# A change to a kernel

A Trainium2 kernel in raw Bass. Each change is traced through the code before it is run; then its result is given, and at the end why.

## The inputs

From the reference program:

~~~python
kernel_name = 'mk_seq_postln_d2_jaxref_r4_341c7e'
~~~

The reference program's inputs, by name, type and shape:

~~~text
L0_attn_x: float32 [4, 512, 512]
L0_attn_qk_w: float32 [512, 512]
L0_attn_vg_w: float32 [1024, 512]
L0_attn_o_w: float32 [512, 512]
L0_attn_a_w: float32 [16, 512]
L0_attn_b_w: float32 [16, 512]
L0_attn_b_bias: float32 [16]
L0_attn_beta_bias: float32 [16]
L0_attn_A_log: float32 [16]
L0_attn_dt_bias: float32 [16]
L0_attn_q_conv_w: float32 [256, 1, 4]
L0_attn_k_conv_w: float32 [256, 1, 4]
L0_attn_v_conv_w: float32 [512, 1, 4]
L0_ffn_gate_weight: float32 [8, 512]
L0_ffn_gate_up_weights: float32 [8, 704, 512]
L0_ffn_down_weights: float32 [8, 512, 352]
L0_ffn_shared_gate_up: float32 [1408, 512]
L0_ffn_shared_down: float32 [512, 704]
L1_attn_in_proj_w: float32 [2048, 512]
L1_attn_conv_w: float32 [1024, 4]
L1_attn_conv_b: float32 [1024]
L1_attn_x_proj_w: float32 [160, 1024]
L1_attn_dt_proj_w: float32 [1024, 128]
L1_attn_dt_proj_b: float32 [1024]
L1_attn_A_log: float32 [1024, 16]
L1_attn_D: float32 [1024]
L1_attn_out_proj_w: float32 [512, 1024]
L1_ffn_W_up: float32 [2048, 512]
L1_ffn_W_gate: float32 [2048, 512]
L1_ffn_W_down: float32 [512, 2048]
~~~

## The kernel

This version passes the check below. Parts that the changes do not touch are left out, as marked.

~~~python
from contextlib import ExitStack
import numpy as np
import concourse.bass as bass
from concourse import mybir
F32 = mybir.dt.float32
F32R = mybir.dt.float32r
BF16 = mybir.dt.bfloat16
U32 = mybir.dt.uint32
ALU = mybir.AluOpType
ACT = mybir.ActivationFunctionType
AX_X = mybir.AxisListType.X
ds = bass.ds
P = 128
B, T, D = 4, 512, 512
# ... lines 15 to 35 left out
DI, NS, DTR = 1024, 16, 128
NDT = DI // P
# ... lines 38 to 43 left out
class Chain:
    def __init__(self, eng, sem, base=0):
        self.eng, self.sem, self.base, self.n = eng, sem, base, 0
    def link(self, ins):
        self.n += 1
        ins.then_inc(self.sem, 1)
        self.eng.wait_ge(self.sem, self.base + self.n)
def build(nc, a, out):
    ctx = ExitStack()
    with ctx:
# ... lines 54 to 90 left out
        def view(at, size, pat=None, **kw):
            v = ar[:, at:at + size]
            return v.rearrange(pat, **kw) if pat else v
# ... lines 94 to 132 left out
        c0 = [0]
        def const(n):
            c0[0] += n
            return cst[:, c0[0] - n:c0[0]]
        ident = const(P)
# ... lines 138 to 150 left out
        mamd = const(NDT)
        malog = const(NDT * NS).rearrange("p (c n) -> p c n", c=NDT)
# ... lines 153 to 155 left out
        dtb2 = sb("dtb2", [P, NDT])
        negA2 = sb("negA2", [P, NDT * NS])
# ... lines 158 to 161 left out
        psum = ctx.enter_context(nc.psum_tensor("psum", [P, 8, 512], F32))
# ... lines 163 to 169 left out
        t_scr = scratch("t_scr", (P, TL * T))
        names = """consts xload wload conv_mm first_ok conv_ok qs_ok g_mm g_free g_out vt_out ab_mm gt_mm gt_a gt_d
        gt_row sq_ok nrm_mm std_ok rinv_ok bc_mm bc_used ab_used dch ach pch ini kx_ok g1_mm g_ev m_out
        m_in t_out t_in v_in pt_ok kx2_ok qx_ok tx_ok ax_ok kt_mm kdx_ok ks_mm r_ok tr_mm vn_ok st_mm
# ... lines 174 to 180 stand in the diff
        names += [f"o_out{b}" for b in range(B)] + ["ol_in0", "ol_in1"]
        s = {n: sem(n) for n in names}
        base = {}
        def renew(new, old, at):
            s[new], base[new] = s[old], at
        def wait(eng, name, n):
            eng.wait_ge(s[name], base[name] + n)
# ... lines 188 to 238 left out
        xpw = view(8192, NDT * (DTR + 2 * NS), "p (k m) -> p k m", k=NDT)
        dtw = view(9472, DI)
        cw = view(10496, 2048, "p (s w) -> p s w", s=2)
        xdt = view(12544, 512)
        bcs = view(13056, 512)
        xs = view(13568, 8192, "p (s c t) -> p s c t", s=2, c=NDT)
        dt = view(21760, 8192, "p (s c t) -> p s c t", s=2, c=NDT)
# ... lines 246 to 251 stand in the diff
        tgu = [view(at, 4096, "p (c w m) -> p c w m", c=4, w=2) for at in GU_AT]
        tdn = [view(at, 4096, "p (c m) -> p c m", c=8) for at in DN_AT]
        tg = view(8192, 2048, "p (c m) -> p c m", c=4)
        ts = view(10240, 1024, "p (s t) -> p s t", s=2)
        tu = view(11264, 1024, "p (s t) -> p s t", s=2)
        ta = view(12288, 1024, "p (s t) -> p s t", s=2)
        bc_scr = scratch("bc_scr", (B, 2 * NS, T))
        def attn_post_sync(sp):
# ... lines 260 to 262 left out
            for b in range(B):
# ... lines 264 to 266 left out
                if b >= 2:
                    sp.wait_ge(s["y_mm"], b - 1)
# ... lines 269 to 277 left out
        def ln_act(act, q):
            square_act(act, q)
            root_act(act, q)
        def square_act(act, q):
            act.wait_ge(s["ln_c"], q + 1)
            nc.scalar.activation(lnsq, x[:, :, (q % B) * T:(q % B + 1) * T], ACT.Square).then_inc(s["ln_sq"], 1)
        def root_act(act, q):
            act.wait_ge(s["ln_var"], q + 1)
            nc.scalar.activation(lnstd, psum[:, 7], ACT.Sqrt, bias=epsc[:, 1:2]).then_inc(s["ln_std"], 1)
        def ln_dve(dve, q):
            center_dve(dve, q)
            scale_dve(dve, q)
        def center_dve(dve, q):
            v = nc.vector
            xb = x[:, :, (q % B) * T:(q % B + 1) * T]
            dve.wait_ge(s["ln_mean"], q + 1)
            v.tensor_tensor(xb, xb, psum[:, 7].unsqueeze(1).broadcast_to([P, KT, T]), ALU.subtract).then_inc(s["ln_c"], 1)
        def scale_dve(dve, q):
            root_inverse_dve(dve, q)
            apply_scale_dve(dve, q)
# ... lines 298 to 336 left out
        def moe_sync(sp):
            def shared(n):
# ... lines 339 to 341 left out
                elif n >= back:
                    sp.wait_ge(s["f_gs"], n - back + 1)
# ... lines 344 to 383 left out
            shared(NA)
            shared(NA + 1)
            store(NBLK - 1)
# ... lines 387 to 395 stand in the diff
        NORM_AT = (3, 4, 6, 7, 8)
        def norm_in(b, c, step):
            if b == 0:
# ... lines 399 to 403 left out
        UN = 4 * NS
        def unit(i):
            return 2 * (i // NS), i % NS
        RING = 6
        bc_in = [(s["bc_in0"], 0), (s["bc_in1"], 0)] + [(s[f"f_gin{u}"], 16 * B * SC // 4) for u in range(4)]
        def wait_bc(eng, k):
# ... lines 410 to 419 stand in the diff
            if kind == "z":
                return (36, 39, 42, 43)[i] if b == B - 1 else 8 + 12 * b + i
            return (37, 38, 40, 41)[i] if b == B - 2 else 16 + 12 * b - 8 * (b == B - 1) + i
        def gu1_part(c):
            return a["gu1"][:, 1024 * c:1024 * c + 1024].rearrange("p (w m) -> p w m", w=2)
        def scan_sync(sp):
# ... lines 426 to 433 left out
            def store_bc(b):
                sp.wait_ge(s["xd_ok"], 2 * b + (2 if b else 1))
                sp.dma_start(bc_scr[b], bcs[0:2 * NS]).then_inc(s["bc_out"], 16)
                sp.wait_ge(s["bc_out"], 16 * (b + 1))
            def fill_bc(k):
                if k >= RING:
                    wait_product(sp, k - RING)
                rows = bc_scr[k // UN].rearrange("(w n) t -> n w t", w=2)[unit(k % UN)[1]]
# ... lines 442 to 447 left out
            for b in range(B):
                for i in range(UN):
                    it = i // 4 if i % 4 == 0 else UN
# ... lines 451 to 454 left out
                    if b == B - 1:
                        if it in (3, 9, 13, 14):
                            load("z", b, (3, 9, 13, 14).index(it))
                        if it in (4, 7, 10, 11):
                            load("out", b - 1, (4, 7, 10, 11).index(it))
                        if it in (6, 7, 8, 9):
                            c = it - 6
                            if c == 0:
                                sp.wait_ge(s["z_ok"], NDT * b)
                            sp.dma_start(tgu[0][:, c], gu1_part(c)).then_inc(s["tg_in0"], 16)
                    elif b and it in (7, 8, 9, 11):
                        load("out", b - 1, (7, 8, 9, 11).index(it))
# ... lines 467 to 470 left out
                    if it == 15 and b == B - 1:
                        sp.wait_ge(s["y_mm"], 2 * B + b)
# ... lines 473 to 496 left out
        def moe_pool(pool):
# ... lines 498 to 514 left out
            def add_rows(b):
                for t in range(4):
                    i = 4 * b + t
                    wait(pool, "cm_a", 2 * i + 2)
                    nc.gpsimd.tensor_tensor(ytk[:, t], ytk[:, t], G[b][:, t, 1], ALU.add).then_inc(s["cm_ok"], 1)
# ... lines 520 to 528 left out
        def scan_pool(pool):
            def times_b(b, i):
                k, (j, n) = UN * b + i, unit(i)
                if i % 32 == 0:
                    pool.wait_ge(s["du_ok"], 2 * b + i // 32 + 1)
                wait_bc(pool, k)
                pool.wait_ge(s["red_mm"], k + 1)
                nc.gpsimd.tensor_tensor(dB[:, k % 4], du[:, j:j + 2],
                                        BC[:, k % RING, 0].unsqueeze(1).broadcast_to([P, 2, T]),
                                        ALU.mult).then_inc(s["db_ok"], 1)
            def times_c(k):
                pool.wait_ge(s["sc"], 4 + 2 * k + 2)
# ... lines 541 to 553 stand in the diff
                for u in range(2):
                    n = 2 * h + u
                    pool.wait_ge(s["t_s"], n + 2)
                    pool.wait_ge(s["t_up"], n + 2)
                    pool.wait_ge(s["tl_ok"], n + 1)
                    nc.gpsimd.tensor_tensor(ta[:, u], ts[:, u], tu[:, u], ALU.mult).then_inc(s["t_act"], 1)
        def route_exp(act, b):
            act.wait_ge(s["rt_d"], b + 1)
            nc.scalar.activation(r_e, r_e, ACT.Exp).then_inc(s["rt_a"], 1)
        def moe_act(act):
            cp = nc.scalar.copy
            def silu(n):
                act.wait_ge(s["f_g"], n + 1)
                if n >= 2:
                    act.wait_ge(s["f_act"], n - 1)
                nc.scalar.activation(hs[pair(n)], psum[:, 4], ACT.Silu).then_inc(s["f_s"], 1)
            def round_h(n):
# ... lines 571 to 573 left out
                cp(hah[pair(n)], ha[pair(n)]).then_inc(s["f_hh"], 1)
# ... lines 575 to 583 left out
            def hi(k, j):
# ... lines 585 to 591 left out
                p, c0, c1 = piece[j]
                cp(whi[u][0:p, c0:c1], wraw[u][0:p, c0:c1]).then_inc(s["wh_ok"], 1)
# ... lines 594 to 614 left out
            def scale_rows(i):
# ... lines 616 to 619 left out
                for w, o in ((0, ytk[:, t]), (1, G[b][:, t, 1])):
                    nc.scalar.activation(o, G[b][:, t, w], ACT.Identity, scale=wtop[:, w, i:i + 1]).then_inc(s["cm_a"], 1)
# ... lines 622 to 636 left out
            for h in range(NH):
                nx = h // 2 + 1
# ... lines 639 to 641 left out
                if nx < NBLK:
                    hi(nx, 2 * (h % 2))
# ... lines 644 to 647 left out
                if nx < NBLK:
                    hi(nx, 2 * (h % 2) + 1)
# ... lines 650 to 653 left out
            for n in range(NA, NS2):
                silu(n)
                round_h(n)
                b, part = norm_of(n)
                if part == 0:
                    square_act(act, B + b)
                if part == 1:
                    root_act(act, B + b)
# ... lines 662 to 665 left out
        def scan_act(act):
            act.sem_inc(s["dt_ok"], 2)
            ch = Chain(act, s["ach2"])
            ch.link(nc.scalar.activation(negA2[:], malog.rearrange("p c n -> p (c n)"), ACT.Exp))
            ch.link(nc.scalar.mul(negA2[:], negA2[:], -1.0))
            ch.link(nc.scalar.mul(dtb2[:], mamc[:, :, 5], 2.0))
            def first_tap(b, c):
                act.wait_ge(s["c_mm"], NDT * b + c + 1)
                if b and c < 2:
                    act.wait_ge(s["sp_f"], 2 * b)
                if c >= 2:
                    act.wait_ge(s["c_sil"], NDT * b + c - 1)
                nc.scalar.activation(cacc[:, c % 2], psum[:, 4 + c % 2], ACT.Identity, scale=mamc[:, c, 3:4],
                                     bias=mamc[:, c, 4:5]).then_inc(s["c_first"], 1)
            def silu(b, c):
                act.wait_ge(s["c_ok"], 2 + NDT * b + c + 1)
                if b >= 2:
                    act.wait_ge(s["z_ok"], NDT * (b - 2) + c + 1)
                nc.scalar.activation(xs[:, b % 2, c], cacc[:, c % 2], ACT.Silu).then_inc(s["c_sil"], 1)
            def bc_out(b):
                act.wait_ge(s["xp_mm"], 2 * b + (2 if b else 1))
                if b:
                    act.wait_ge(s["bc_out"], 16 * b)
                nc.scalar.copy(bcs[0:2 * NS], psum[0:2 * NS, 5]).then_inc(s["xd_ok"], 1)
# ... lines 690 to 722 stand in the diff
                act.wait_ge(s["red_mm"], 4 + UN * b + NS * (pair + 1))
                for i in range(2):
                    nc.scalar.copy(dt[:, b % 2, 2 * pair + i], psum[:, i]).then_inc(s["ys_ok"], 1)
            for c in range(NDT + 1):
                if c < NDT:
                    first_tap(0, c)
                if c:
                    silu(0, c - 1)
                if c == 3:
                    square_act(act, 2 * B - 1)
                if c == 6:
# ... lines 734 to 788 stand in the diff
                act.dma_start(to[part].rearrange("p c m -> p (c m)" if t == "dn" else "p c w m -> p (c w m)"),
                              a[name][:, 4096 * part:4096 * part + 4096]).then_inc(s[f"{done}{part}"], 16)
        def weight_sums_act(act):
# ... lines 792 to 801 left out
            for j in range(12):
                act.wait_ge(s[f"ab_in{j % 3}"], 16 * (j // 3 + 1))
                nc.scalar.activation(absw[j % 3], absw[j % 3], ACT.Abs, accum_out=tsc[:, j:j + 1]).then_inc(s["ab_ok"], 1)
# ... lines 805 to 807 left out
        def ternary_act(act):
            act.sem_inc(s["t_s"], 1)
            act.sem_inc(s["t_up"], 1)
            def silu(n):
                act.wait_ge(s["t_act"], n + 1)
                act.wait_ge(s["t_g"], n + 1)
                nc.scalar.activation(ts[:, n % 2], psum[:, GT_BANK[n % 2]], ACT.Silu, scale=tsc[:, 15:16]).then_inc(s["t_s"], 1)
            def up(n):
                act.wait_ge(s["t_u"], n + 1)
                nc.scalar.activation(tu[:, n % 2], psum[:, 5], ACT.Identity, scale=tsc[:, 16:17]).then_inc(s["t_up"], 1)
# ... lines 818 to 824 left out
            act.wait_ge(s["z_ok"], NDT * B)
# ... lines 826 to 828 left out
            for b in range(B):
                for c in range(NC1):
                    n = NC1 * b + c
                    silu(n)
# ... lines 833 to 835 left out
                    if q is not None:
                        square_act(act, q)
                    up(n)
                    q = norm_in(b, c, 3)
                    if q is not None:
                        root_act(act, q)
# ... lines 842 to 852 left out
            for i in range(2):
                half = slice(256 * i, 256 * i + 256)
                act.wait_ge(s["ln_var"], q + 1 + i)
                nc.scalar.activation(lnstd[:, half], psum[:, 7 - i, 0:256], ACT.Sqrt, bias=epsc[:, 1:2]).then_inc(s["ln_std"], 1)
        def route_dve(dve, b, ch):
# ... lines 858 to 869 left out
            v.tensor_tensor(both[:, tb], hot[:, 0, tb], hot[:, 1, tb], ALU.add).then_inc(s["mk_ok"], 1)
# ... lines 871 to 907 left out
        def residual_only(dve, q):
            xb = x[:, :, (q % B) * T:(q % B + 1) * T]
            dve.wait_ge(s["y_mm"], q + 1)
            nc.vector.tensor_tensor(xb, xb, psum[:, 0:4], ALU.add).then_inc(s["x_ok"], 1)
        def moe_dve(dve, ch):
            v = nc.vector
            def split_gu(n):
# ... lines 915 to 918 left out
                v.tensor_copy(guh[pair(n)], gu[slot(n)]).then_inc(s["f_gh"], 1)
                dve.wait_ge(s["f_gh"], n + 1)
                v.tensor_tensor(gul[pair(n)], gu[slot(n)], guh[pair(n)].bitcast(F32), ALU.subtract).then_inc(s["f_gs"], 1)
            def split_dn(n):
# ... lines 923 to 926 left out
                v.tensor_copy(dnh[pair(n)], dn[slot(n)]).then_inc(s["f_dh"], 1)
                dve.wait_ge(s["f_dh"], n + 1)
                v.tensor_tensor(dnl[pair(n)], dn[slot(n)], dnh[pair(n)].bitcast(F32), ALU.subtract).then_inc(s["f_ds"], 1)
            def gate_times_up(n):
# ... lines 931 to 934 left out
                v.tensor_tensor(ha[pair(n)], hs[pair(n)], psum[:, 5], ALU.mult).then_inc(s["f_act"], 1)
            def rest(n):
# ... lines 937 to 939 left out
                v.tensor_tensor(hal[pair(n)], ha[pair(n)], hah[pair(n)].bitcast(F32), ALU.subtract).then_inc(s["f_hl"], 1)
# ... lines 941 to 943 left out
            def add_shared(b):
# ... lines 945 to 948 left out
                v.tensor_tensor(xb, xb, psum[:, 0:4], ALU.add).then_inc(s["sx_ok" if b < B - 1 else "x_ok"], 1)
            def lo(k, j):
                u = k % 2
                wait(dve, "wh_ok", 4 * k + j + 1)
                p, c0, c1 = piece[j]
# ... lines 954 to 972 left out
            def add_routed(i):
# ... lines 974 to 979 left out
                v.tensor_tensor(xt, xt, psum[:, 6].rearrange("p (k m) -> p k m", k=KT), ALU.add).then_inc(s["x_ok"] if last else s["cx_ok"], 1)
# ... lines 981 to 1000 left out
            for h in range(NH):
                nx = h // 2 + 1
# ... lines 1003 to 1007 left out
                if nx < NBLK:
                    lo(nx, 2 * (h % 2))
                    lo(nx, 2 * (h % 2) + 1)
# ... lines 1011 to 1014 left out
            for n in range(NA, NS2):
# ... lines 1016 to 1028 left out
                if part == 0:
                    center_dve(dve, B + b)
                if part == 1:
                    scale_dve(dve, B + b)
# ... lines 1033 to 1035 left out
        def residual_dve(dve, q):
            xb = x[:, :, (q % B) * T:(q % B + 1) * T]
            dve.wait_ge(s["y_mm"], q + 1)
            nc.vector.tensor_tensor(xb, xb, psum[:, 0:4], ALU.add).then_inc(s["x_ok"], 1)
            dve.wait_ge(s["x_ok"], q + 1)
            ln_dve(dve, q)
        def residual_tile(dve, b, m):
            xb = x[:, m, b * T:(b + 1) * T]
            if m < 3:
                dve.wait_ge(s["out_mm"], 3 * b + m + 1)
            else:
                dve.wait_ge(s["y_mm"], 2 * B + b + 1)
            bank = OUT_BANK if b < B - 1 else LAST_BANK[m]
            nc.vector.tensor_tensor(xb, xb, psum[:, bank], ALU.add).then_inc(s["res_ok" if m < 3 else "x_ok"], 1)
        def scan_dve(dve):
# ... lines 1051 to 1053 left out
            dve.sem_inc(s["sc"], 4)
            def conv(b, c):
                dve.wait_ge(s["c_first"], NDT * b + c + 1)
                o, ps = cacc[:, c % 2], psum[:, 4 + c % 2]
                for j in (1, 2, 3):
                    ins = v.scalar_tensor_tensor(out=o[:, j:], in0=ps[:, 0:T - j], scalar=mamc[:, c, 3 - j:4 - j],
                                                 in1=o[:, j:], op0=ALU.mult, op1=ALU.add)
# ... lines 1061 to 1076 stand in the diff
                v.tensor_tensor(du[:, 4 * h:4 * h + 4], dt[:, b % 2, 4 * h:4 * h + 4], xs[:, b % 2, 4 * h:4 * h + 4],
                                ALU.mult).then_inc(s["du_ok"], 1)
            def scan(k, t):
# ... lines 1080 to 1087 stand in the diff
                dve.wait_ge(s["sc"], 4 + 2 * k + 2)
# ... lines 1089 to 1099 stand in the diff
                conv(0, c)
                if c == 2:
                    center_dve(dve, 2 * B - 1)
# ... lines 1103 to 1149 stand in the diff
            v = nc.vector
            dve.wait_ge(s["sum_mm"], 1)
            mean = tsc[:, 12:15]
            ch.link(v.tensor_reduce(mean, psum[:, 7, 0:12].rearrange("p (w h) -> p w h", h=4), AX_X, ALU.add))
            ch.link(v.tensor_scalar(mean, mean, D / (F1 * D), EPS_T, ALU.mult, ALU.add))
# ... lines 1155 to 1157 left out
        def ternary_dve(dve):
# ... lines 1159 to 1181 left out
            def residual(b):
                q = 3 * B + b
                xb = x[:, :, b * T:(b + 1) * T]
                dve.wait_ge(s["y_mm"], q + 1)
                v.scalar_tensor_tensor(out=xb, in0=psum[:, 0:4], scalar=tsc[:, 17:18], in1=xb, op0=ALU.mult,
                                       op1=ALU.add).then_inc(s["x_ok"], 1)
# ... lines 1188 to 1191 left out
            residual_tile(dve, B - 1, 0)
            quantise(0, 1)
            residual_tile(dve, B - 1, 1)
            quantise(1, 1)
            residual_tile(dve, B - 1, 2)
            quantise(2, 0)
            residual_tile(dve, B - 1, 3)
# ... lines 1199 to 1223 left out
            for m in range(KT):
                xb = x[:, m, q % B * T:q % B * T + T]
                dve.wait_ge(s["y_mm"], 4 * B + m)
                v.scalar_tensor_tensor(out=xb, in0=psum[:, m], scalar=tsc[:, 17:18], in1=xb, op0=ALU.mult,
                                       op1=ALU.add).then_inc(s["x_ok"], 1)
# ... lines 1229 to 1247 left out
        G_BANK, U_BANK = (4, 0), (5, 1)
        NA = 2 * SC
        NS2 = B * SC
        def pair(n):
# ... lines 1252 to 1262 left out
        def moe_pe(pe):
            mm, tr = nc.tensor.matmul, nc.tensor.transpose
            def gate_or_up(n, w):
                b, done = n // SC, ("f_g", "f_u")[w]
                if w == 0:
                    pe.wait_ge(s["xl_ok"], b + 1)
                    pe.wait_ge(s["f_gh"], n + 1)
                    pe.wait_ge(s["f_gs"], n + 1)
# ... lines 1271 to 1329 left out
            def gate_or_up_b(h, w):
                u = h // 2 % 2
                bank, free, done = ((G_BANK, "bs_ok", "bg_mm"), (U_BANK, "ba_ok", "bu_mm"))[w]
# ... lines 1333 to 1424 left out
            pe.sem_inc(s["y_mm"], B)
        def scan_pe(pe):
            mm = nc.tensor.matmul
            pe.wait_ge(s["xw_in"], 32)
            def proj(kind, b, c, bank, done):
                n = slot_of(kind, b, c // 2)
                pe.wait_ge(s[f"cw_in{n % 2}"], 16 * (n // 2 + 1))
                for k in range(KT):
                    at = ((c % 2) * KT + k) * P
                    ins = mm(psum[:, bank], cw[:, n % 2, at:at + P], x[:, k, b * T:(b + 1) * T], start=(k == 0), stop=(k == KT - 1))
# ... lines 1435 to 1438 left out
            def x_tile(b, c):
                if b:
                    if c < 2:
                        pe.wait_ge(s["dt_ok"], 2 + NDT * b)
                        if b >= 2:
                            pe.wait_ge(s["z_ok"], NDT * (b - 1))
                else:
                    pe.wait_ge(s["ln_done"], B + 1)
                pe.wait_ge(s["c_ok"], NDT * b + c + 1)
                pe.wait_ge(s["ln_done"], B + b + 1)
                proj("x", b, c, 4 + c % 2, "c_mm")
            def bc_part(b, h):
                if h == 0:
                    pe.wait_ge(s["c_sil"], NDT * (b + 1))
                for k in range(4 * h, 4 * h + 4):
                    ins = mm(psum[0:2 * NS, 5], xpw[:, k, DTR:], xs[:, b % 2, k], start=(k == 0), stop=(k == NDT - 1))
                if h:
                    ins.then_inc(s["xp_mm"], 1)
            def xdt_part(b, h):
                if h == 0:
                    pe.wait_ge(s["c_sil"], NDT * (b + 1))
                for k in range(4 * h, 4 * h + 4):
                    ins = mm(psum[:, 4], xpw[:, k, 0:DTR], xs[:, b % 2, k], start=(k == 0), stop=(k == NDT - 1))
                if h:
                    ins.then_inc(s["xp_mm"], 1)
            def dt_tiles(b, c0):
                pe.wait_ge(s["xd_ok"], 2 * b + 2)
                pe.wait_ge(s["c_ok"], 2 + NDT * (b + 1))
                for c in (c0, c0 + 1):
                    pe.wait_ge(s["dt_ok"], NDT * b + c + 1)
                    mm(psum[:, 4 + c % 2], dtw[:, c * P:(c + 1) * P], xdt, start=True, stop=True).then_inc(s["dt_mm"], 1)
            def sums(b, i):
# ... lines 1471 to 1479 stand in the diff
                    pe.wait_ge(s["dt_ok"], 2 + NDT * min(b + 2, B))
                else:
                    pe.wait_ge(s["z_ok"], NDT * b + c - 1)
                proj("z", b, c, 4 + c % 2, "z_mm")
            def output_last(m):
                b, n = B - 1, slot_of("out", B - 1, m)
                pe.wait_ge(s[f"cw_in{n % 2}"], 16 * (n // 2 + 1))
                if m == 0:
                    pe.wait_ge(s["z_ok"], NDT * b + NDT - 2)
                if m == 2:
                    pe.wait_ge(s["ys_ok"], NDT * B)
                for k in range(NDT):
                    if m == 0 and k == NDT - 2:
                        pe.wait_ge(s["z_ok"], NDT * B)
# ... lines 1494 to 1496 left out
                pe.drain().then_inc(s["out_mm" if m < 3 else "y_mm"], 1)
            def output(b, m, h):
                n = slot_of("out", b, m)
                if h == 0:
                    pe.wait_ge(s["z_ok"], NDT * (b + 1))
# ... lines 1502 to 1504 left out
                    if m:
                        pe.wait_ge(s["res_ok"], 3 * b + m)
# ... lines 1507 to 1509 left out
                if h:
                    ins.then_inc(s["cw_used"], 1)
                    pe.drain().then_inc(s["out_mm" if m < 3 else "y_mm"], 1)
            for c in range(NDT):
                x_tile(0, c)
# ... lines 1515 to 1519 left out
            for part in (bc_part, xdt_part):
                part(0, 0)
                part(0, 1)
            for c in range(0, NDT, 2):
                dt_tiles(0, c)
            for b in range(B):
                nx = b + 1 if b + 1 < B else None
                out_at = OUT_AT if nx else OUT_LAST
                for i in range(UN):
                    sums(b, i)
                    if b:
                        if i % 2 and i < 2 * NDT:
                            z_tile(b - 1, i // 2)
                        if i in out_at:
                            o = out_at.index(i)
                            output(b - 1, o // 2, o % 2)
                    if b == B - 1 and i in Z_LAST:
                        z_tile(b, Z_LAST.index(i))
                    if b >= 2:
                        if i == 15:
                            mean_pe(pe, 2 * B + b - 2)
# ... lines 1541 to 1554 stand in the diff
            mm = nc.tensor.matmul
            for b in range(B):
                def down(c):
                    pe.wait_ge(s["tl_ok"], NC1 * b + c + 3)
# ... lines 1559 to 1567 left out
                def down_last(cs):
                    for c in cs:
                        pe.wait_ge(s["tl_ok"], NC1 * b + c + 3)
                    for m in range(KT):
# ... lines 1572 to 1575 left out
                        pe.drain().then_inc(s["y_mm"], 1)
                for c in range(NC1):
# ... lines 1578 to 1580 left out
                    for w, bank in ((0, GT_BANK[c % 2]), (1, 5)):
# ... lines 1582 to 1585 left out
                        for k in range(KT):
# ... lines 1587 to 1589 left out
                            mm(psum[:, bank], wt, txh[:, k], start=(k == 0), stop=False)
                            ins = mm(psum[:, bank], wt, txl[:, k], start=False, stop=(k == KT - 1))
# ... lines 1592 to 1600 left out
                if b + 1 < B:
                    down(NC1 - 2)
                    down(NC1 - 1)
                    pe.drain().then_inc(s["y_mm"], 1)
# ... lines 1605 to 1708 left out
        def _(act):
# ... lines 1710 to 1718 left out
            for b in range(B):
                for c in range(NQKV + 1):
                    if c < NQKV:
# ... lines 1722 to 1724 left out
                        nc.scalar.activation(acc[:, c % 2], psum[:, 4 + c % 4], ACT.Identity,
                                             scale=convw[:, c, 3:4]).then_inc(s["first_ok"], 1)
# ... lines 1727 to 1732 left out
                    if c == 4:
# ... lines 1734 to 1742 left out
                        nc.scalar.activation(gt[1], gt[1], ACT.Exp, scale=-1.0).then_inc(s["gt_a"], 1)
# ... lines 1744 to 1746 left out
                    if c == 6:
# ... lines 1748 to 1750 left out
                        nc.scalar.activation(tmpA[0:64, 3], psum[0:64, 0], ACT.Sqrt, bias=epsc[0:64, 0:1]).then_inc(s["std_ok"], 1)
                    if c == 7:
                        act.wait_ge(s["gt_d"], 2 * b + 2)
                        nc.scalar.activation(rows[0:H, 0], gt[0], ACT.Exp, scale=negA[:]).then_inc(s["gt_row"], 1)
# ... lines 1755 to 1780 left out
            def o_root(b):
                if b:
                    act.wait_ge(s["on2"], 4 * b)
                for j in range(4):
                    act.wait_ge(s["ms_mm"], 4 * b + j + 1)
                    nc.scalar.activation(ostd[:, j], psum[:, 4 + j % 2], ACT.Sqrt, bias=epsc[:, 2:3]).then_inc(s["ostd_ok"], 1)
# ... lines 1787 to 1801 left out
        def _(dve):
# ... lines 1803 to 1813 left out
            for b in range(B):
                for c in range(NQKV):
# ... lines 1816 to 1824 left out
                    if c == 5:
                        dve.wait_ge(s["gt_a"], 2 * b + 1)
                        v.tensor_scalar(gt[2], gt[1], 1.0, None, ALU.add).then_inc(s["gt_d"], 1)
# ... lines 1828 to 1830 left out
                    if c == 6:
                        dve.wait_ge(s["gt_a"], 2 * b + 2)
                        ch.link(v.tensor_tensor(gt[3], gt[3], gt[1], ALU.subtract))
                        v.scalar_tensor_tensor(out=gt[0], in0=gt[0], scalar=0.0, in1=gt[3], op0=ALU.max,
                                               op1=ALU.add).then_inc(s["gt_d"], 1)
# ... lines 1836 to 1896 left out
            with dve.Fori(0, NCH // 2) as half:
                for u in range(2):
# ... lines 1899 to 1908 left out
                    v.tensor_tensor(R[:, u], R[:, u], V[:, :, ds(i, 1), :].rearrange("p l o v -> p l (o v)"), ALU.add).then_inc(s["r_ok"], 1)
# ... lines 1910 to 1915 left out
                    v.tensor_tensor(S[:, 1 - u], S[:, 1 - u], psum[:, 7, 0:256].rearrange("p (l v) -> p l v", l=TL),
                                    ALU.add).then_inc(s["s_ok"], 1)
# ... lines 1918 to 1941 left out
        def _(pe):
# ... lines 1943 to 1949 left out
            pe.sem_inc(s["red_mm"], 4)
# ... lines 1951 to 2085 left out
            for b in range(B):
# ... lines 2087 to 2095 left out
                ins.then_inc(s["y_mm"], 1)
# ... lines 2097 to 2105 left out
def kernel(**inp):
# ... lines 2107 to 2132 left out
    conv = np.concatenate([g["L0_attn_q_conv_w"], g["L0_attn_k_conv_w"], g["L0_attn_v_conv_w"]])[:, 0]
# ... lines 2134 to 2139 left out
    mamd = g["L1_attn_D"].reshape(NDT, P).T
# ... lines 2141 to 2154 left out
    gate = np.zeros((rows_all, D), f)
# ... lines 2156 to 2193 left out
~~~

## The check

Each version is built for the chip and then run in the instruction-level simulator with its race detector on. The run must end, and the outputs must be finite and agree with the reference within bounds. A version can fail by a data race, a semaphore race, a deadlock, NaN or inf, wrong values, a read of memory that it has not written, or a refusal by the build. The simulator fills memory that was never written with NaN and refuses most reads of bytes that still belong to an earlier tile.

## Change 1, to the kernel above

~~~diff
--- before.py
+++ after.py
@@ -174,7 +174,7 @@
         s_ok o_mm o_ok osq_ok ostd_ok og_ok ms_mm kst_ok kst_mm xl_in on2 orv y_mm x_ok zr_out rl_out mk_ok sc_out gt_in0 gt_in1 ln_mean ln_c
         ln_c2 ln_sq ln_var ln_std ln_done out_done dvx lg_mm rt_d rt_a f_du f_g f_u
         f_s f_act xw_in cw_used c_mm c_first c_ok c_sil xp_mm xd_ok bc_out dt_mm dt_ok
-        sp_a sp_d sp_f du_ok out_mm res_ok da_ok db_ok sc hc_ok hp_ok red_mm ys_ok y_ok z_mm z_ok f_gh f_gs
+        sp_a sp_d sp_f du_ok out_mm res_ok da_ok db_ok sc hc_ok hp_ok red_mm ys_ok dg_ok z_mm z_ok f_gh f_gs
         f_dh f_ds f_hh f_hl xh_ok xl_ok th_ok tl_ok ab_ok sum_mm sc_ok tq_ok t_g t_u t_s
         t_up t_act t_dn ach2 dch2 dch3 ab_in0 ab_in1 ab_in2""".split()
         names += [f"f_gin{i}" for i in range(4)] + [f"f_din{i}" for i in range(4)] + ["cw_in0", "cw_in1"] + [f"bc_in{q}" for q in range(2)]
@@ -246,6 +246,7 @@
         du = view(29952, 4096, "p (c t) -> p c t", c=NDT)
         BC = view(34048, 6144, "p (r w t) -> p r w t", r=6, w=2)
         dB = view(40192, 4096, "p (s j t) -> p s j t", s=4, j=2)
+        dgl = view(46336, 512, "p (s t m) -> p s t m", s=2, t=2)
         cacc = view(44288, 1024, "p (s t) -> p s t", s=2)
         spu = view(44288, 2048)
         spe = tmpA[:].rearrange("p c t -> p (c t)")
@@ -387,9 +388,11 @@
             for n in range(NA + 2, NS2):
                 shared(n)
         OUT_BANK = 7
-        OUT_AT = (31, 33, 36, 38, 42, 44, 47, 49)
-        OUT_LAST = (31, 33, 36, 38, 43, 45, 48, 50)
-        RES_AT = (35, 40, 46, 52)
+        X_AT = 16
+        OUT_AT = (32, 34, 41, 42, 45, 46, 49, 50)
+        RES_AT = (36, 44, 48, 52)
+        OUT_LAST = (31, 33, 38, 39, 45, 46, 49, 50)
+        RES_LAST = (36, 42, 48, 54)
         LAST_BANK = (2, 3, 0, 1)
         Z_LAST = (20, 22, 40, 42, 54, 56, 59, 61)
         Z_GATE = (24, 26, 44, 46, 58, 60)
@@ -410,10 +413,7 @@
             landed, base = bc_in[k % RING]
             eng.wait_ge(landed, base + 16 * (k // RING + 1))
         def wait_product(eng, k):
-            if k % 2:
-                eng.wait_ge(s["hp_ok"], k // 2 + 1)
-            else:
-                eng.wait_ge(s["hc_ok"], k // 2 + 1)
+            eng.wait_ge(s["hc_ok" if k % 2 else "hp_ok"], k // 2 + 1)
         def slot_of(kind, b, i):
             if kind == "x":
                 return (12 * b - 12 if b >= 2 else 4 * b) + i
@@ -541,13 +541,14 @@
                 nc.gpsimd.tensor_tensor(dB[:, k % 4], dB[:, k % 4],
                                         BC[:, k % RING, 1].unsqueeze(1).broadcast_to([P, 2, T]),
                                         ALU.mult).then_inc(s["hp_ok"], 1)
-            for b in range(B):
-                for i in range(UN):
-                    times_b(b, i)
-                    k = UN * b + i
-                    if i % 2 and k >= 3:
-                        times_c(k - 2)
-            times_c(UN * B - 1)
+            times_b(0, 0)
+            times_b(0, 1)
+            for k in range(0, UN * B, 2):
+                if k + 2 < UN * B:
+                    times_b((k + 2) // UN, (k + 2) % UN)
+                times_c(k)
+                if k + 2 < UN * B:
+                    times_b((k + 3) // UN, (k + 3) % UN)
         def ternary_pool(pool):
             pool.sem_inc(s["t_act"], 2)
             with pool.Fori(0, B * NC1 // 2) as h:
@@ -690,33 +691,54 @@
             def xdt_out(b):
                 act.wait_ge(s["xp_mm"], 2 * b + (1 if b else 2))
                 nc.scalar.copy(xdt, psum[:, 4]).then_inc(s["xd_ok"], 1)
+            def dt_parts(b, c0):
+                if b and c0 == 0:
+                    act.wait_ge(s["db_ok"], UN * (b - 1) + UN // 2)
+                    act.wait_ge(s["sp_f"], 2 * b)
+                for c in (c0, c0 + 1):
+                    act.wait_ge(s["dt_mm"], NDT * b + c + 1)
+                    nc.scalar.activation(spe[:, c * T:(c + 1) * T], psum[:, 4 + c % 2], ACT.Abs, bias=dtb2[:, c:c + 1])
+                    nc.scalar.activation(du[:, c], psum[:, 4 + c % 2], ACT.Relu, bias=dtb2[:, c:c + 1]).then_inc(s["dt_ok"], 1)
             def dt_in(b, c0):
                 for c in (c0, c0 + 1):
                     act.wait_ge(s["dt_mm"], NDT * b + c + 1)
-                    if b >= 2 and c == 0:
+                    if b >= 2 and c0 == 4:
                         act.wait_ge(s["y_mm"], 2 * B + b - 1)
                     nc.scalar.activation(dt[:, b % 2, c], psum[:, 4 + c % 2], ACT.Identity, bias=dtb2[:, c:c + 1]).then_inc(s["dt_ok"], 1)
+            def abs_half(b):
+                z = dt[:, b % 2, 4:8].rearrange("p c t -> p (c t)")
+                act.wait_ge(s["dt_ok"], 2 + NDT * (b + 1))
+                act.wait_ge(s["sp_f"], 2 * b + 1)
+                ch.link(nc.scalar.activation(spe, z, ACT.Abs))
+                ch.link(nc.scalar.activation(z, z, ACT.Relu))
             def exp_half(b, h):
-                act.wait_ge(s["dt_ok"], 2 + NDT * b + 4 * h + 4)
-                if b or h:
-                    act.wait_ge(s["sp_f"], 2 * b + h)
-                ch.link(nc.scalar.activation(spe, dt[:, b % 2, 4 * h:4 * h + 4].rearrange("p c t -> p (c t)"), ACT.Abs))
-                nc.scalar.activation(spe, spe, ACT.Exp, scale=-1.0).then_inc(s["sp_a"], 1)
+                if h == 0:
+                    act.wait_ge(s["dt_ok"], 2 + NDT * b + 4)
+                    act.wait_ge(s["c_sil"], NDT * (b + 1))
+                ch.link(nc.scalar.activation(spe, spe, ACT.Exp, scale=-1.0))
+                nc.scalar.activation(spu, spe, ACT.Identity, bias=1.0).then_inc(s["sp_a"], 1)
             def log_half(b, h):
                 act.wait_ge(s["sp_d"], 2 * b + h + 1)
                 nc.scalar.activation(spu, spu, ACT.Ln).then_inc(s["sp_a"], 1)
+            def skip_diag(b, pair):
+                q = 4 * b + pair
+                if q >= 2:
+                    act.wait_ge(s["red_mm"], 4 + NS * (q - 1))
+                for t in range(2):
+                    c = 2 * pair + t
+                    nc.scalar.activation(dgl[:, q % 2, t], ident, ACT.Identity, scale=mamd[:, c:c + 1]).then_inc(s["dg_ok"], 1)
             def decay(b, i, t):
                 k, (j, n) = UN * b + i, unit(i)
                 if i % 32 == 0 and t == 0:
                     act.wait_ge(s["sp_f"], 2 * b + i // 32 + 1)
                 if k % 2 == 0:
+                    bank = 6
+                    if k or t:
+                        act.wait_ge(s["sc"], 4 + (2 * k + 1 if t else 2 * (k - 2) + 2))
+                else:
                     bank = 2 + t
-                    if k and t == 0:
+                    if k > 1 and t == 0:
                         act.wait_ge(s["hc_ok"], k // 2)
-                else:
-                    bank = 6
-                    if k >= 2 or t:
-                        act.wait_ge(s["sc"], 4 + (2 * k + 1 if t else 2 * (k - 2) + 2))
                 at = (j + t) * NS + n
                 nc.scalar.activation(psum[:, bank], dt[:, b % 2, j + t], ACT.Exp, scale=negA2[:, at:at + 1]).then_inc(s["da_ok"], 1)
             def sums_out(b, pair):
@@ -734,55 +756,66 @@
                     root_act(act, 2 * B - 1)
             bc_out(0)
             xdt_out(0)
-            for h in range(2):
-                dt_in(0, 4 * h)
-                dt_in(0, 4 * h + 2)
-                exp_half(0, h)
-                log_half(0, h)
+            dt_parts(0, 0)
+            dt_parts(0, 2)
+            exp_half(0, 0)
+            dt_in(0, 4)
+            dt_in(0, 6)
+            skip_diag(0, 0)
+            log_half(0, 0)
+            abs_half(0)
+            exp_half(0, 1)
+            log_half(0, 1)
+            decay(0, 0, 0)
             for b in range(B):
                 nx = b + 1 if b + 1 < B else None
                 for i0 in range(0, UN, 2):
-                    decay(b, i0, 0)
                     decay(b, i0, 1)
                     decay(b, i0 + 1, 0)
-                    for i in (i0, i0 + 1):
-                        if b:
-                            if i == 1:
-                                exp_half(b, 1)
-                            if i == 2:
-                                sums_out(b - 1, 3)
-                            if i == 5:
-                                log_half(b, 1)
-                        if i in (18, 34, 50):
-                            sums_out(b, i // NS - 1)
-                        if b >= 2:
-                            if i == 23:
-                                square_act(act, 2 * B + b - 2)
-                            if i == 28:
-                                root_act(act, 2 * B + b - 2)
-                        if nx:
-                            c = (i - 22) // 2
-                            if i % 2 == 0 and 0 <= c < NDT:
-                                first_tap(nx, c)
-                            c = (i - 25) // 2
-                            if i % 2 and 0 <= c < NDT:
-                                silu(nx, c)
-                            if i == 43:
-                                xdt_out(nx)
-                            if i == 47:
-                                bc_out(nx)
-                            if i == 52:
-                                dt_in(nx, 0)
-                            if i == 54:
-                                dt_in(nx, 2)
-                                exp_half(nx, 0)
-                            if i == 57:
-                                dt_in(nx, 4)
-                            if i == 59:
-                                log_half(nx, 0)
-                            if i == 61:
-                                dt_in(nx, 6)
                     decay(b, i0 + 1, 1)
+                    if i0 + 2 < UN:
+                        decay(b, i0 + 2, 0)
+                    elif nx:
+                        decay(nx, 0, 0)
+                    if i0 % NS == 0 and (b or i0):
+                        sums_out(b if i0 else b - 1, (i0 // NS + 3) % 4)
+                    if i0 % NS == 8 and (nx or i0 < 3 * NS):
+                        skip_diag(b if i0 < 3 * NS else nx, (i0 // NS + 1) % 4)
+                    if b:
+                        if i0 == 2:
+                            abs_half(b)
+                        if i0 == 4:
+                            exp_half(b, 1)
+                        if i0 == 6:
+                            log_half(b, 1)
+                    if b >= 2:
+                        if i0 == 22:
+                            square_act(act, 2 * B + b - 2)
+                        if i0 == 28:
+                            root_act(act, 2 * B + b - 2)
+                    if nx:
+                        c = (i0 - X_AT - 6) // 2
+                        if 0 <= c < NDT:
+                            silu(nx, c)
+                        c = (i0 - X_AT - 2) // 2
+                        if 0 <= c < NDT:
+                            first_tap(nx, c)
+                        if i0 == 40:
+                            xdt_out(nx)
+                        if i0 == 42:
+                            bc_out(nx)
+                        if i0 == 46:
+                            dt_parts(nx, 0)
+                        if i0 == 50:
+                            dt_parts(nx, 2)
+                        if i0 == 52:
+                            exp_half(nx, 0)
+                        if i0 == 54:
+                            dt_in(nx, 4)
+                        if i0 == 56:
+                            log_half(nx, 0)
+                        if i0 == 60:
+                            dt_in(nx, 6)
             sums_out(B - 1, 3)
             for t, part in (("dn", 0), ("gu", 2), ("gu", 3), ("dn", 1)):
                 to, name, done = (tdn, "dn1", "td_in") if t == "dn" else (tgu, "gu1", "tg_in")
@@ -1061,16 +1094,18 @@
                     if j < 3:
                         ch.link(ins)
                 ins.then_inc(s["c_ok"], 1)
-            def log1p_parts(b, h):
+            def log1p_rest(b, h):
                 dve.wait_ge(s["sp_a"], 4 * b + 2 * h + 1)
-                ch.link(v.tensor_scalar(spu, spe, 1.0, None, ALU.add))
                 v.scalar_tensor_tensor(out=spe, in0=spu, scalar=-1.0, in1=spe, op0=ALU.add, op1=ALU.subtract).then_inc(s["sp_d"], 1)
             def softplus(b, h):
                 d = dt[:, b % 2, 4 * h:4 * h + 4].rearrange("p c t -> p (c t)")
+                r = d if h else du[:, 0:4].rearrange("p c t -> p (c t)")
                 dve.wait_ge(s["sp_d"], 2 * b + h + 1)
                 dve.wait_ge(s["sp_a"], 4 * b + 2 * h + 2)
                 ch.link(v.tensor_tensor(spu, spu, spe, ALU.subtract))
-                v.scalar_tensor_tensor(out=d, in0=d, scalar=0.0, in1=spu, op0=ALU.max, op1=ALU.add).then_inc(s["sp_f"], 1)
+                if b >= 2 and h == 0:
+                    dve.wait_ge(s["y_mm"], 2 * B + b - 1)
+                v.tensor_tensor(d, r, spu, ALU.add).then_inc(s["sp_f"], 1)
             def times_dt(b, h):
                 dve.wait_ge(s["sp_f"], 2 * b + h + 1)
                 dve.wait_ge(s["c_sil"], NDT * b + 4 * h + 4)
@@ -1080,8 +1115,8 @@
                 if t == 0:
                     dve.wait_ge(s["db_ok"], k + 1)
                 dve.wait_ge(s["da_ok"], 2 * k + t + 1)
-                dA = psum[:, 6 if k % 2 else 2 + t]
-                h = dB[:, k % 4, t] if k % 2 else dA
+                dA = psum[:, 2 + t if k % 2 else 6]
+                h = dA if k % 2 else dB[:, k % 4, t]
                 v.tensor_tensor_scan(h, dA, dB[:, k % 4, t], 0.0, ALU.mult, ALU.add).then_inc(s["sc"], 1)
             def times_c(k):
                 wait_bc(dve, k)
@@ -1089,11 +1124,8 @@
                 v.tensor_tensor(dB[:, k % 4], psum[:, 2:4], BC[:, k % RING, 1].unsqueeze(1).broadcast_to([P, 2, T]),
                                 ALU.mult).then_inc(s["hc_ok"], 1)
             def gate(b, c):
-                xc, yc = xs[:, b % 2, c], dt[:, b % 2, c]
+                yc = dt[:, b % 2, c]
                 dve.wait_ge(s["ys_ok"], NDT * b + c + 1)
-                v.scalar_tensor_tensor(out=yc, in0=xc, scalar=mamd[:, c:c + 1], in1=yc, op0=ALU.mult,
-                                       op1=ALU.add).then_inc(s["y_ok"], 1)
-                dve.wait_ge(s["y_ok"], NDT * b + c + 1)
                 dve.wait_ge(s["z_mm"], NDT * b + c + 1)
                 v.tensor_tensor(yc, yc, psum[:, 4 + c % 2], ALU.mult).then_inc(s["z_ok"], 1)
             for c in range(NDT):
@@ -1103,47 +1135,50 @@
                 if c == 6:
                     scale_dve(dve, 2 * B - 1)
             for h in range(2):
-                log1p_parts(0, h)
+                log1p_rest(0, h)
                 softplus(0, h)
-            times_dt(0, 0)
-            times_dt(0, 1)
+                times_dt(0, h)
             for b in range(B):
                 nx = b + 1 if b + 1 < B else None
+                res_at = RES_AT if nx else RES_LAST
                 for i0 in range(0, UN, 2):
                     k = UN * b + i0
                     scan(k, 0)
+                    if k:
+                        times_c(k - 1)
                     scan(k, 1)
                     scan(k + 1, 0)
-                    times_c(k)
                     scan(k + 1, 1)
-                    for i in (i0, i0 + 1):
-                        if b:
-                            if i == 2:
-                                log1p_parts(b, 1)
-                            if i == 6:
-                                softplus(b, 1)
-                            if i == 8:
-                                times_dt(b, 1)
-                            if i % 2 and 5 <= i < 5 + 2 * NDT:
-                                gate(b - 1, i // 2 - 2)
-                            if i in RES_AT:
-                                residual_tile(dve, b - 1, RES_AT.index(i))
-                        if b == B - 1 and i in Z_GATE:
-                            gate(b, Z_GATE.index(i))
-                        if b >= 2:
-                            if i == 19:
-                                center_dve(dve, 2 * B + b - 2)
-                            if i == 28:
-                                scale_dve(dve, 2 * B + b - 2)
-                        if nx:
-                            if i % 2 and 21 <= i < 21 + 2 * NDT:
-                                conv(nx, (i - 21) // 2)
-                            if i == 56:
-                                log1p_parts(nx, 0)
-                            if i == 60:
-                                softplus(nx, 0)
-                            if i == 61:
-                                times_dt(nx, 0)
+                    if b:
+                        if i0 == 6:
+                            log1p_rest(b, 1)
+                        if i0 == 8:
+                            softplus(b, 1)
+                        if i0 == 10:
+                            times_dt(b, 1)
+                        c = (i0 - 4) // 2
+                        if 0 <= c < NDT:
+                            gate(b - 1, c)
+                        if i0 in res_at:
+                            residual_tile(dve, b - 1, res_at.index(i0))
+                    if b == B - 1 and i0 in Z_GATE:
+                        gate(b, Z_GATE.index(i0))
+                    if b >= 2:
+                        if i0 == 18:
+                            center_dve(dve, 2 * B + b - 2)
+                        if i0 == 28:
+                            scale_dve(dve, 2 * B + b - 2)
+                    if nx:
+                        c = (i0 - X_AT - 4) // 2
+                        if 0 <= c < NDT:
+                            conv(nx, c)
+                        if i0 == 54:
+                            log1p_rest(nx, 0)
+                        if i0 == 58:
+                            softplus(nx, 0)
+                        if i0 == 60:
+                            times_dt(nx, 0)
+            times_c(UN * B - 1)
             for c in range(len(Z_GATE), NDT):
                 gate(B - 1, c)
         def scales_dve(dve, ch):
@@ -1471,9 +1506,14 @@
                 k, (j, n) = UN * b + i, unit(i)
                 if n == 0 and k:
                     pe.wait_ge(s["ys_ok"], NDT * b + j)
+                if n == 0:
+                    q = 4 * b + j // 2
+                    pe.wait_ge(s["dg_ok"], 2 * q + 2)
+                    for t in range(2):
+                        mm(psum[:, t], dgl[:, q % 2, t], xs[:, b % 2, j + t], start=True, stop=False)
                 wait_product(pe, k)
                 for t in range(2):
-                    ins = mm(psum[:, t], ident, dB[:, k % 4, t], start=(n == 0), stop=(n == NS - 1))
+                    ins = mm(psum[:, t], ident, dB[:, k % 4, t], start=False, stop=(n == NS - 1))
                 ins.then_inc(s["red_mm"], 1)
             def z_tile(b, c):
                 if c < 2:
@@ -1541,14 +1581,14 @@
                         if i == 22:
                             var_pe(pe, 2 * B + b - 2)
                     if nx:
-                        if i % 2 == 0 and 16 <= i < 16 + 2 * NDT:
-                            x_tile(nx, i // 2 - 8)
-                        if i in (40, 41):
-                            xdt_part(nx, i - 40)
-                        if i in (43, 45):
-                            bc_part(nx, (i - 43) // 2)
-                        if i in (50, 52, 54, 58):
-                            dt_tiles(nx, 2 * (50, 52, 54, 58).index(i))
+                        if i % 2 == 0 and X_AT <= i < X_AT + 2 * NDT:
+                            x_tile(nx, (i - X_AT) // 2)
+                        if i in (37, 38):
+                            xdt_part(nx, i - 37)
+                        if i in (39, 40):
+                            bc_part(nx, i - 39)
+                        if i in (43, 47, 51, 57):
+                            dt_tiles(nx, 2 * (43, 47, 51, 57).index(i))
             for m in range(KT):
                 output_last(m)
         def ternary_pe(pe):
~~~

### Trace

1. Hunks in order.
- Semaphore `y_ok` becomes `dg_ok`.
- New `dgl` covers columns 46336..46848.
- PE and DVE schedule tuples change.
- `wait_product` swaps parity: odd k is on `hc_ok` (DVE), even k on `hp_ok` (Pool).
- The Pool order is rewritten.
- ACT gets `dt_parts`, `abs_half`, `skip_diag`, a new `exp_half`, swapped decay banks (even 6, odd 2/3) and a new loop.
- DVE gets `log1p_rest`, a softplus that reads `du`, swapped scan destinations, a gate without the D term, and a new loop.
- PE gets a diagonal matmul that starts each sum.
- The PE x, xdt, bc and dt positions move.

2. Space. `spu` is 44288+2048 = 46336, where `dgl` begins, so they touch without overlapping. `dB` ends at 44288. `dgl` ends at 46848, or 187392 bytes at four bytes. The arena size, `GU_AT` and `absw` are left out. The early load into `tgu[0]` waits for `z_ok` of NDT*b, which suits the freed `xs[0]` but does not prove its address.

3. Banks. decay(k even, t=0) waits `sc` 4+2(k-2)+2, so scan(k-2,1) has finished. decay(k,1) waits 4+2k+1, so scan(k,0) has finished. For odd k, decay(3,0) waits `hc_ok` 1, which is times_c(1) leaving banks 2 and 3; decay(63,0) waits 31, which is times_c(61). k=1 has no earlier user inside the scan. `da_ok` rises in order (0,0),(0,1),(1,0),(1,1),(2,0), matching `2*k + t + 1`. Banks 2, 3 and 6 are guarded.

4. Pool against DVE. Pool runs b0, b1, then b2, c0, b3, then b4, c2, b5. b4 needs `red_mm` 5, so sums(0) and `hp_ok` 1 from c0, already issued. b5 needs sums(1), so DVE times_c(1), issued after scan(2,0), which needs only b2 and decay(2,0). At k=62 Pool runs b64, c62, b65. b64 needs `du_ok` 2nx+1, from DVE i0=60, whose scans need b60 and b61 only. The last product is DVE times_c(255) after the loop. Could Pool refill a `dB` slot that is still in use? times_b(k) waits for sums(k-4), so no. There is no cycle.

5. Softplus buffers. `dt_parts` writes `spe` after `sp_f` 2b (the last softplus reader was softplus(b-1,1)), and `du[:,0:4]` after `db_ok` UN*(b-1)+32, the last Pool read of j 0..3. The Abs has no increment, but the later Relu on the same strict-FIFO queue does, and `exp_half` waits `dt_ok` 2+8b+4. The Exp is linked before Identity reads it. `spu` overlays `cacc`: exp_half(b,0) waits `c_sil` 8(b+1), and first_tap waits `sp_f` 2b. `abs_half` waits `sp_f` 2b+1 before reusing `spe`, and exp_half(b,1) follows its links. The formula stays relu(z)+ln(u)-((u-1)-e).

6. Does anything still guard `dt[:, b%2, 0:4]` for b=2? The old wait at c==0 is gone, but softplus now makes the first write there and waits `y_mm` 2B+b-1. `dt_in` guards 4..7 with the same wait at c0==4. Output(b-2) ends at PE i=50 of block b-1, before ACT 54 and DVE 58. Both halves are covered.

7. Softplus timing. exp at ACT 52 needs dt_parts at 46 and 50, fed by PE 43 and 47. PE 47 needs `dt_ok` from ACT 46; PE 51 needs ACT 50; PE 57 needs ACT 54. DVE log1p_rest at 54 needs ACT 52, log_half at ACT 56 needs DVE 54, and softplus at 58 needs ACT 56. decay(nx,0,0) at ACT 62 needs softplus at 58. In the next block: ACT 2, ACT 4, DVE 6, ACT 6, DVE 8 and DVE 10. ACT issues its decays for i0=6 before log_half, so DVE can reach its own 6.

8. Diagonal term. skip_diag writes q=0 up front, then q=1, 2, 3 at i0=8, 24, 40 and next-block q=4 at 56. q=2 waits `red_mm` 20, so sums(15) is over and slot 0 is free. q=4 waits 52, so sums(47) is over. PE waits `dg_ok` 2q+2. The product is diag(D_c) times `xs[:, b%2, 2*pair+t]`, matching `j + t`. start=True clears each bank once; the identity matmuls then accumulate until n=15. PE waited on `c_sil` in `xdt_part`. Overwriting `xs` two blocks on waits `z_ok`, whose gate waited `ys_ok`, which followed those sums. The D term is therefore not lost or counted twice. The ACT read of `ident` with a [P,1] scale is legal.

9. sums_out. At i0=16, 32, 48 the pairs are 0, 1, 2; at i0=0 it is (b-1, 3). sums(16) waits `ys_ok` 8b+2. ACT at 16 waits for sums(15), which needs times_c(15), issued by DVE after scan(16,0). That scan needs decay(16,0), issued at ACT i0=14. No cycle forms.

10. x, conv and z. x_tile(nx,c) at PE 16+2c needs conv c-2 at DVE 16+2c. first_tap is at ACT 18+2c, conv at DVE 20+2c, silu at ACT 22+2c. At one i0 silu(c-2) precedes first_tap(c), as needed. x_tile(nx,0) waits for gate 7 at DVE 18; scan(19) needs sums(15), already done. silu 7 is at ACT 36, xdt at PE 37/38, bc at 39/40, copies at ACT 40/42. `xp_mm` and `xd_ok` keep xdt first.

11. Output. Tiles finish at PE 34, 42, 46, 50; residuals are at DVE 36, 44, 48, 52; next tiles start at 41, 45, 49. Last block: ends 33, 39, 46, 50; residuals 36, 42, 48, 54; starts 38, 45, 49. DVE 48 waits `out_mm` 3 from PE 46, which needs Pool c46 and so scan(46,1), already issued. Weight slots 36..43 are consumed z, out, out, z, out, out, z, z, matching `slot_of`.

12. Weight loads on sync. Middle out3 loads at i=44 and likely needs out1 used, now PE 42 instead of 38. sums(42) follows Pool b44, which needs BC 44. If sync fills row 44 before loading, it passes; if it loads first and fills no further ahead, it stalls. The same edge exists at i=36 against PE 34. Lines 442 to 447 and 473 to 496, which hold the fills that set this order, are left out.

13. Tail. output_last(0) uses bank 2 after sums(63), hence after times_c(63). Gate 5 at 60 precedes z_tile 7 at PE 61. Gates 6 and 7 follow the last sums_out. PE z_tile(B-1,0) at 20 follows Pool c20, so scan(20,1), issued after gate 7 at DVE 18.

14. Weighing. No printed line gives a fault. The riskiest new access is `dgl` reuse, closed by `act.wait_ge(s["red_mm"], 4 + NS * (q - 1))`. Remaining doubts are the hidden arena occupant at 46336 and the sync fill order, the latter a possible deadlock. The forecast is a pass.

Verdict before the run: it passes the check (chance of passing: 80 in 100).

### Result

The version passed the check. It also gave the right result on a Trainium2 chip.

## Why change 1 passed

A near version deadlocked:

~~~text
DeadlockException: Deadlock detected!
simulate(): machine quiescent with 53 timeline(s) still parked — deadlock:
  core 0 I-10433: parked on SemWait { wait: SyncWait { sync_type: semaphore, id: 202, ant_name: Some("db_ok"), wait_mode: sem_ge_imm, wait_value: Some(234), wait_reg: None }, receive_overhead_ns: 11 }
  core 0 I-1522: parked on SemWait { wait: SyncWait { sync_type: semaphore, id: 185, ant_name: Some("cw_used"), wait_mode: sem_ge_imm, wait_value: Some(41), wait_reg: None }, receive_overhead_ns: 0 }
[cut]
~~~

From that version to this one:

~~~diff
--- before.py
+++ after.py
@@ -392,6 +392,6 @@
         OUT_AT = (32, 34, 41, 42, 45, 46, 49, 50)
         RES_AT = (36, 44, 48, 52)
-        OUT_LAST = (31, 33, 36, 38, 43, 45, 48, 50)
-        RES_LAST = (35, 40, 46, 52)
+        OUT_LAST = (31, 33, 38, 39, 45, 46, 49, 50)
+        RES_LAST = (36, 42, 48, 54)
         LAST_BANK = (2, 3, 0, 1)
         Z_LAST = (20, 22, 40, 42, 54, 56, 59, 61)
~~~

The easiest place to break is residual placement, because the new DVE loop visits even positions only: `for i0 in range(0, UN, 2)` with `if i0 in res_at`. PE still visits every i, so odd entries in `OUT_LAST` are harmless, but an odd entry in a residual tuple is silently skipped. This version's `RES_LAST = (36, 42, 48, 54)` and `RES_AT = (36, 44, 48, 52)` are all even. Each residual is also placed where the output before it can finish.

The near version had 35 first in `RES_LAST`, so tile 0 of the last block's residuals was never issued. PE at i=36 starts `output(2, 1, 0)`, which waits `res_ok` 3*2+1 = 7, and only that residual supplies the seventh increment. PE has done sums(228), so `red_mm` is 4+229 = 233. Pool's times_b(233) needs 234, so `db_ok` stops at 233, and the printed wait for 234 is DVE's scan(233,0), at i=41. Residual 1 at i0=40 comes after it.

The `cw_used` 41 wait is likely the sync load of slot 40, held because output tile 1 never released slot 38. That counter's start is in left-out lines. The rule comes from the code; the message fits it exactly.

The trace in hindsight. Step 11 decided it, with step 4's rule that times_b(k) waits for sums(k-4). It listed the last block's residuals at 36, 42, 48, 54 against output ends 33, 39, 46, 50. It did not say that a residual position must be even to be issued at all.

Step 1 is false in "The PE x, xdt, bc and dt positions move": the x tiles stay at 16, 18, up to 30, since X_AT is 16 and the index was already i//2-8. The other three do move.

Steps 2 and 12 left doubts resting on left-out lines: the arena around 46336 and the sync fill order. The simulator run settles both for the check, and the separate chip run gave the right result.

To carry over. When a loop changes from visiting every index to every second one, check each position in the schedule tuples it tests for membership: an odd entry is dropped without an error, and a semaphore wait elsewhere may depend on it.
